# A change to a kernel

A Trainium2 kernel in raw Bass. Each change is traced through the code before it is run; then its result is given, and at the end why.

## The inputs

The reference program's inputs, by name, type and shape:

~~~text
x: float32 [8, 512, 512]
ctx_1024: float32 [8, 120, 512]
L0_xattn_Wk: float32 [512, 512]
L0_xattn_Wv: float32 [512, 512]
L0_xattn_bv: float32 [512]
L0_xattn_Wq: float32 [512, 512]
L0_xattn_bq: float32 [512]
L0_xattn_Wo: float32 [512, 512]
L0_xattn_bo: float32 [512]
L0_ffn_Wg: float32 [512, 8]
L0_ffn_bg: float32 [8]
L0_ffn_W1: float32 [8, 512, 512]
L0_ffn_b1: float32 [8, 512]
L0_ffn_W2: float32 [8, 512, 512]
L0_ffn_b2: float32 [8, 512]
~~~

## The kernel

This version passes the check below. Parts that the changes do not touch are left out, as marked.

~~~python
import concourse.bass as bass
from concourse import mybir
from contextlib import ExitStack
F32 = mybir.dt.float32
F16 = mybir.dt.float16
I32 = mybir.dt.int32
ALU = mybir.AluOpType
ACT = mybir.ActivationFunctionType
AX = mybir.AxisListType
P = 128
D = 512
C = D // P
B = 8
S = 512
K = 120
E = 8
T = B * S
EM = E + 1
EPS = 1e-5
SCALE = float(D) ** -0.5
NT = T // P
U = 8
G = 4
NTURN = NT // U
ROW = D + 4
# ... lines 26 to 28 left out
R = 8
# ... lines 30 to 37 left out
BIAS_LO = 32
# ... lines 39 to 48 left out
NW = 2 * C
WSCALE = 64.0
NEARLY = E - 2
GAP = 2
M = 2
NM = 4
# ... lines 55 to 63 left out
    def __init__(self, sem, base=0):
        self.sem, self.base, self.n = sem, base, 0
# ... lines 66 to 100 left out
def build(nc, x, ctx_in, Wk, Wv, bv, Wq, bq, Wo, bo, Wg, bg, W1, b1, W2, b2, out):
# ... lines 102 to 106 left out
    with ctx:
        def sb(name, shape, dt=F32):
            return ctx.enter_context(nc.sbuf_tensor(name, shape, dt))
        def sem(name):
            return ctx.enter_context(nc.semaphore(name))
        wall = sb("expert_weights", [P, (E * NW + GAP) * D])
        w_split = wall[:, :].bitcast(F16)
        w_of = wall[:, GAP * D:].rearrange("p (e m n) -> p e m n", e=E, m=2)
        kv = sb("keys_values_then_rows_b2", [P, 2 * B * D + R * ROW - R * D])
        kvb = kv[:, 0:2 * B * D].rearrange("p (b m n) -> p b m n", b=B, m=2)
        work = sb("work", [P, U * ROW + 4 * D])
        bias_area = sb("key_bias_split_then_geluT", [P, B * P])
        bias_rows = bias_area[0:BIAS_LO + 1, 0:B * P // 2].bitcast(F16)
        val_gate = sb("value_gate_columns", [K, B * EM])
        split_area = sb("key_bias_then_xn2", [P, B * P])
        key_bias = split_area[0:1 + EM, :]
        b_stage = bias_area[0:BIAS_ROWS, 0:D]
        b_split = sb("b2_split", [BIAS_ROWS, D], F16)
        b1_cols = sb("b1_columns", [P, E, C])
        expert_hot = sb("expert_rows_one_hot", [BIAS_ROWS, E], F16)
        ident = sb("identity", [P, P])
        ones_f = sb("ones_f32", [P, P])
        ones_h = sb("ones_f16", [P, P], F16)
        before = sb("strictly_before", [P, P], F16)
        wg_sb = sb("gate_weights", [P, C, E])
        bg_bc = sb("gate_bias", [P, E])
        wg_mid = sb("gate_weights_centred", [P, C, EM])
        vg_bias = sb("value_gate_bias", [P, EM])
        base_row = sb("expert_base_rows", [P, E])
        first_pick = sb("first_pick_rank", [P, E])
# ... lines 137 to 142 stand in the diff
        stats = sb("stats", [P, U, 6])
        mv1 = sb("mean_var_x", [P, NT, 2])
        sum_sq = sb("square_sums_x1", [P, U])
        squares = sb("squares_unused", [P, D], mybir.dt.bfloat16)
        ve1 = sb("var_eps_x", [P, NT])
        ve2 = sb("var_eps_x1", [P, U])
# ... lines 149 to 156 left out
        za = sb("gate_and_mean_from_x", [P, NT * EM])
        z = sb("gate_and_mean", [P, U, EM])
# ... lines 159 to 162 left out
        pick = sb("expert_one_hot", [P, G, E], F16)
        picks = sb("group_picks", [P, E], F16)
        seen = sb("picks_seen", [P, 2, E], F16)
# ... lines 166 to 176 left out
        early_v = sb("early_table_scratch", [P, NE * E + 2 * NE])
        rows = work[:, 0:U * ROW].rearrange("p (u r) -> p u r", u=U)
        rest = U * ROW
        xn = work[:, rest:rest + D]
        xnT = [work[:, rest + D * n:rest + D * (n + 1)].rearrange("p (c t) -> p c t", c=C) for n in (1, 2)]
        prob = [work[:, rest + 3 * D + P * n:rest + 3 * D + P * n + K] for n in range(2)]
# ... lines 183 to 190 stand in the diff
        xm = w_of[:, NEARLY - 2, :, :].rearrange("p m n -> p (m n)").rearrange("p (u n) -> p u n", u=M * NM)
        xs = w_of[:, E - 1, :, :].rearrange("p m n -> p (m n)").rearrange("p (u n) -> p u n", u=U)
        wk_sb, wq_sb = (w_of[:, 7, m, :].rearrange("p (c n) -> p c n", c=C) for m in range(2))
        wv_sb, wo_sb = (w_of[:, 5, m, :].rearrange("p (c n) -> p c n", c=C) for m in range(2))
        ov = w_of[:, 7, 1, :].bitcast(F16).rearrange("p (h c n) -> p h c n", h=2, c=C)
        ctxT = w_of[:, 6, :, :].rearrange("p m n -> p (m n)")[:, 0:C * B * K].bitcast(F16)\
            .rearrange("p (h c s) -> p h c s", h=2, c=C)
        rrow = [kv[:, ROW * r:ROW * (r + 1)] for r in range(R)]
# ... lines 199 to 201 left out
        xn2_in = [work[:, rest:rest + D], split_area[:, D:2 * D]]
        xn2_turned = split_area[:, 0:D]
        hid = [work[:, rest + D:rest + 2 * D], work[:, D:2 * D]]
        hid_early = kv[:, b2_at + 4 * D:b2_at + 5 * D]
        hid_turned = [work[:, rest + 3 * D:rest + 4 * D], work[:, 2 * D:3 * D]]
        hid_turned_early = kv[:, b2_at + 5 * D:b2_at + 6 * D]
        hid_in = [work[:, rest + 2 * D:rest + 3 * D], work[:, 0:D]]
        hid_in_early = kv[:, b2_at + 3 * D:b2_at + 4 * D]
        x2T = [w_split[:, E * NW * 2 * D + 2 * D * n:E * NW * 2 * D + 2 * D * (n + 1)].rearrange("p (k t) -> p k t", t=P)
               for n in range(2)]
        gelT = [bias_area[:, D * n:D * (n + 1)].bitcast(F16).rearrange("p (k t) -> p k t", t=P) for n in range(2)]
        xn_of = [xn, split_area[:, D:2 * D]]
        xn2_early = [kv[:, b2_at + D * n:b2_at + D * (n + 1)] for n in range(2)]
        ge_at = b2_at + 2 * D
        ge = kv[:, ge_at:ge_at + NJL * E].rearrange("p (j e) -> p j e", j=NJL)
        tv = kv[:, ge_at + NJL * E:ge_at + NJL * (E + 4)].rearrange("p (v j) -> p v j", v=4)
# ... lines 218 to 225 left out
        def hid_in_of(t):
            return hid_in_early if t.half and isinstance(t.j, int) and t.j < NE - 3 else hid_in[t.half]
        bank = [ctx.enter_context(nc.psum_tensor(f"bank{n}", [P, D], F32)) for n in range(8)]
        ranks = bank[1][:, 0:G * E]
        early_ends = bank[1][:, P:P + E]
        ends = bank[1][:, 0:E]
# ... lines 232 to 237 stand in the diff
        high_done = sem("weights_hi_done")
        low_done = sem("weights_lo_done")
        pool_split = sem("weights_split_by_pool")
        b1_in = sem("b1_loaded")
        b_in = sem("b2_loaded")
        b_high = sem("b2_hi_done")
# ... lines 244 to 249 left out
        dve_seq = sem("vector_sequence")
        pool_waits = sem("pool_waits_passed")
        sp_waits = sem("sync_waits_passed")
        pre_mm = sem("preparation_products")
        pre_act = sem("preparation_copies_act")
        rows_split = sem("row_weights_split_parts")
        bias_parts = sem("key_bias_split_parts")
        pre_dve = sem("preparation_copies_dve")
        xg_in = [sem(f"x_group_loaded_{g}") for g in range(NM)]
# ... lines 259 to 308 left out
            else:
                eng.wait_ge(low_done, shared(n) + 1)
        jobs = []
        def job(eng, count=1):
            jobs.extend([eng] * count)
            return len(jobs) - count
# ... lines 315 to 333 stand in the diff
        def copied(eng, n):
            if jobs[n] != "both":
                eng.wait_ge(pre_act if jobs[n] == "act" else pre_dve, copies(jobs[n], n))
            else:
                eng.wait_ge(pre_dve, copies("dve", n))
        def each_step(eng, step, first, end, head=None):
# ... lines 340 to 350 left out
        def _(sp):
            def chunked(w):
                return w.rearrange("(c p) n -> p c n", p=P)
            def load_expert(e, loaded):
                for m, w in enumerate((W1, W2)):
                    sp.dma_start(wall[:, bass.ds((e * NW + m * C + GAP) * D, C * D)].rearrange("p (c n) -> p c n", c=C),
                                 w[bass.ds(e, 1)].rearrange("e (p c) n -> p (e c) n", c=C)).then_inc(loaded, 16)
            for c in range(C):
                sp.dma_start(wk_sb[:, c, :], chunked(Wk)[:, c, :]).then_inc(wkq_in[c], 16)
                sp.dma_start(wq_sb[:, c, :], chunked(Wq)[:, c, :]).then_inc(wkq_in[c], 16)
            def load_group(n):
                g = n % NM
# ... lines 363 to 380 stand in the diff
            def load_x(t, u):
                need(sp, x1_done, 2 * t - 2 * U + 2)
                sp.dma_start(xs[:, u, :], x_rows[bass.ds(t * P, P), :]).then_inc(x_in[u], 16)
            for u in range(U):
                if u == C:
                    load_expert(NEARLY - 1, w_early[NEARLY - 1])
                    sp.wait_ge(pre_mm, NJOBS)
                    sp.wait_ge(pre_dve, copies("dve"))
                    sp.wait_ge(bias_parts, 2)
# ... lines 390 to 392 left out
            load_expert(E - 2, w_late)
# ... lines 394 to 472 left out
        def _(pool):
            seq = Count(pool_seq)
            def link(ins):
                seq.inc(ins)
                pool.wait_ge(pool_seq, seq.value)
# ... lines 478 to 480 left out
            nc.gpsimd.memset(key_bias, 0.0).then_inc(consts, 1)
            nc.gpsimd.memset(bias_rows, 0.0).then_inc(consts, 1)
# ... lines 483 to 505 left out
            nc.gpsimd.memset(wg_mid[:, :, E], -1.0 / D).then_inc(consts, 1)
# ... lines 507 to 511 left out
            def split(n):
                pool.wait_ge(w_early[n // NW], 32)
                if n >= GAP:
                    split_by(pool, n - GAP)
                src = wall[:, (n + GAP) * D:(n + GAP + 1) * D]
                hi, lo = (w_split[:, n * 2 * D + D * h:n * 2 * D + D * (h + 1)] for h in range(2))
# ... lines 518 to 523 stand in the diff
            link(nc.gpsimd.tensor_scalar(ve1[:, :], mv1[:, :, 1], EPS, 1.0, ALU.add, ALU.mult))
            link(nc.gpsimd.tensor_tensor(rstd1[:, :], ve1[:, :], half[:, :], ALU.pow))
            link(nc.gpsimd.tensor_scalar(negm1[:, :], mv1[:, :, 0], -1.0, 0.0, ALU.mult, ALU.add))
            nc.gpsimd.tensor_scalar(za[:, :].rearrange("p (t e) -> p t e", t=NT)[:, :, E], negm1[:, :], 1.0, 0.0, ALU.mult,
                                    ALU.add).then_inc(scal1, 1)
            nc.gpsimd.tensor_tensor(nmr1[:, :], negm1[:, :], rstd1[:, :], ALU.mult).then_inc(scal1, 1)
            nc.gpsimd.tensor_tensor(std1[:, :], ve1[:, :], rstd1[:, :], ALU.mult).then_inc(scal1, 1)
            for e in range(E + 1):
                pool.dma_start(routed[SPAN * e:SPAN * e + P, :], pad_row).then_inc(pad_out, 16)
            pool.wait_ge(pre_mm, NJOBS)
            pool.wait_ge(pre_dve, copies("dve"))
            link(nc.gpsimd.iota(ids, pattern=[[P, U]], base=0, channel_multiplier=1))
            def scale(c, n, g):
                gs = slice(G * g, G * (g + 1))
                wait_apart(pool, stats2, G * n + G, pool_waits)
                c.inc(nc.gpsimd.tensor_scalar(ve2[:, gs], sum_sq[:, gs], 1.0 / D, EPS, ALU.mult, ALU.add))
# ... lines 540 to 542 left out
                c.inc(nc.gpsimd.tensor_scalar(rows[:, gs, D], z[:, gs, E], -1.0, 0.0, ALU.mult, ALU.add))
                c.inc(nc.gpsimd.tensor_scalar(negm2[:, gs], z[:, gs, E], 1.0, 0.0, ALU.mult, ALU.add))
                c.inc(nc.gpsimd.tensor_tensor(zs[:, :, :], z[:, gs, 0:E],
                                              rows[:, gs, D + 1].unsqueeze(2).to_broadcast([P, G, E]), ALU.mult))
                wait_apart(pool, pool_seq, c.value, pool_waits)
                nc.gpsimd.tensor_tensor(zl[:, :, :], zs[:, :, :], bg_bc[:, :].unsqueeze(1).to_broadcast([P, G, E]),
                                        ALU.add).then_inc(scal2, 1)
# ... lines 550 to 565 left out
            pool.wait_ge(ld["bg"], 16)
# ... lines 567 to 572 left out
            def residual(t):
# ... lines 574 to 583 left out
                nc.gpsimd.tensor_tensor(row[:, 0:D], row[:, 0:D], kv[:, bass.ds(ex + b2_at, D)],
                                        ALU.add).then_inc(res_ready, 1)
# ... lines 586 to 611 left out
        def _(act):
            chunk_rows = "(c p) -> c p"
            act.dma_start(brow12[0:C, :], bq.rearrange(chunk_rows, p=P)).then_inc(ld["bias"], 16)
            act.dma_start(brow12[C:2 * C, :], bv.rearrange(chunk_rows, p=P)).then_inc(ld["bias"], 16)
            act.dma_start(brow12[2 * C:3 * C, :], bo.rearrange(chunk_rows, p=P)).then_inc(ld["bias"], 16)
            act.dma_start(wg_sb[:, :, :], Wg.rearrange("(c p) e -> p c e", p=P)).then_inc(ld["wg"], 16)
            act.dma_start(b1_cols[:, :, :], b1.rearrange("e (p c) -> p e c", c=C)).then_inc(b1_in, 16)
            def copy(n, dst, src, scale=1.0):
                assert jobs[n] in ("act", "both")
                act.wait_ge(pre_mm, n + 1)
                nc.scalar.activation(dst, src, ACT.Copy, scale=scale).then_inc(pre_act, 1)
            def high(n):
                if n >= GAP:
# ... lines 625 to 664 stand in the diff
                copy(n, key_bias.rearrange("o (b k) -> o b k", b=B)[:, 4 * h:4 * h + 4, 0:K],
                     bank[n % 8][0:1 + EM, 0:4 * K].rearrange("p (b k) -> p b k", b=4), 1.0 / WSCALE)
            act.wait_ge(pre_act, copies("act", J_KB + 1))
            nc.scalar.activation(bias_rows[0:1, :], key_bias[0:1, :], ACT.Copy).then_inc(bias_parts, 1)
            def high_of(e):
                act.wait_ge(w_early[e], 32)
                for n in range(e * NW, (e + 1) * NW):
                    high(n)
            high_of(NEARLY - 3)
            high_of(NEARLY - 2)
            def normalise(t, j, turn):
                last = isinstance(t, int) and t >= NT - U
                act.wait_ge(x_last_in[j] if last else x_in[j], 16 if last else turn * 16 + 16)
                need(act, tx_done, t - 1)
                src = xs2[j] if last else xs[:, j, :]
                nc.scalar.activation(xn_of[t % 2], src, ACT.Identity, bias=nmr1[:, bass.ds(t, 1)],
                                     scale=rstd1[:, bass.ds(t, 1)]).then_inc(xn_ready, 1)
            def xT(t, j):
                act.wait_ge(tx_done, t + 1)
                need(act, s_done, t - 1)
                nc.scalar.activation(xnT[j % 2], bank[0][:, :].rearrange("p (c t) -> p c t", c=C),
                                     ACT.Copy).then_inc(xT_done, 1)
# ... lines 687 to 709 left out
            act.wait_ge(pre_mm, J_VG + 1)
            act.wait_ge(bias_parts, 2)
            step(-1, U - 1, -1)
            high_of(NEARLY - 1)
            act.wait_ge(pre_mm, NJOBS)
            for k in range(0, NT):
                step(k, k % U, k // U)
                for n in HIGH_AT.get(k, ()):
                    if n == NEARLY * NW:
                        act.wait_ge(w_late, 32)
                    if n >= (E - 1) * NW:
                        act.wait_ge(w_last[n % NW], 16)
                    high(n)
            def x2_high(t):
                act.wait_ge(x2t_done, t.j + 1)
                if isinstance(t.j, int) and t.j < 2:
                    act.wait_ge(low_done, shared(E * NW - 1 + t.j))
                need(act, h_done, t.j - 1)
                nc.scalar.activation(x2T[t.half][:, 0:C, :], xn2_turned.rearrange("p (c t) -> p c t", c=C),
                                     ACT.Copy).then_inc(x2h_done, 1)
            def copy_hidden(t):
# ... lines 731 to 734 left out
                nc.scalar.activation(hid_of(t), bank[UP_BANK[t.half]][:, :], ACT.Copy, scale=1.0 / WSCALE).then_inc(hc_done, 1)
# ... lines 736 to 743 left out
            def g_high(t):
                act.wait_ge(g_done, C * t.j + C)
                need(act, y_done, t.j - 1)
                nc.scalar.activation(gelT[t.half][:, 0:C, :], hid_turned_of(t).rearrange("p (c t) -> p c t", c=C),
                                     ACT.Copy).then_inc(gh_done, 1)
            def copy_bias(n):
                act.wait_ge(bc_mm, n + 1)
                nc.scalar.activation(kv[:, b2_at + D * n:b2_at + D * (n + 1)], bank[SPREAD_BANK[n % 3]][:, :], ACT.Copy,
                                     scale=1.0 / WSCALE).then_inc(bc_done, 1)
# ... lines 753 to 788 left out
        def _(dve):
            seq = Count(dve_seq)
            def link(ins):
                seq.inc(ins)
                dve.wait_ge(dve_seq, seq.value)
            def ready(n):
                assert jobs[n] == "dve"
                dve.wait_ge(pre_mm, n + 1)
            def low_part(n, a, src, scale=1.0):
                assert jobs[n] == "both"
                dve.wait_ge(pre_act, copies("act", n))
                nc.vector.scalar_tensor_tensor(a[1], src, scale, a[0], ALU.mult, ALU.subtract).then_inc(pre_dve, 1)
            def moments_of_x(n):
                dve.wait_ge(xg_in[n % NM], 16 * (n // NM + 1))
                for u in range(M):
                    seq.inc(nc.vector.bn_stats(stats[:, u, :], xm[:, M * (n % NM) + u, :]))
                dve.wait_ge(dve_seq, seq.value)
# ... lines 806 to 814 stand in the diff
            dve.wait_ge(pre_dve, copies("dve", J_BIAS))
            n = J_GSUM
            ready(n)
# ... lines 818 to 827 stand in the diff
                                               WSCALE, w_split[:, bass.ds(n * 2 * D, D)], ALU.mult,
# ... lines 829 to 874 stand in the diff
            dve.wait_ge(scal1, 3)
            def pick_experts(c, n, g):
                def link(ins):
                    c.inc(ins)
                    dve.wait_ge(dve_seq, c.value)
                def over_e(a):
                    return a.unsqueeze(2).to_broadcast([P, G, E])
                def over_t(a):
                    return a.unsqueeze(1).to_broadcast([P, G, E])
# ... lines 884 to 886 left out
                link(nc.vector.tensor_tensor(zt[:, :, :], zt[:, :, :], over_t(first_pick[:, :]), ALU.mult))
# ... lines 888 to 890 left out
            def place(c, n, g):
                gs = slice(G * g, G * (g + 1))
                def link(ins):
                    c.inc(ins)
                    dve.wait_ge(dve_seq, c.value)
# ... lines 896 to 898 left out
                with nc.allow_low_precision(reason="row numbers and counts below 64 are exact"):
                    nc.vector.tensor_reduce(slot_i[:, gs], zt[:, :, :], AX.X, ALU.add).then_inc(slotted, 1)
# ... lines 901 to 903 left out
            def read_scores(t, j):
                dve.wait_ge(s_done, t + 1)
                nc.vector.tensor_scalar(za[:, bass.ds(t * EM, E)], bank[2 + j % 2][:, K:P], std1[:, bass.ds(t, 1)], None,
                                        ALU.mult).then_inc(s_read, 1)
                nc.vector.tensor_reduce(negmax[:, j:j + 1], bank[2 + j % 2][:, 0:K], AX.X, ALU.max,
                                        negate=True).then_inc(s_read, 1)
            def pT(t, j):
                dve.wait_ge(pt_done, t + 1)
                need(dve, pv_done, t - 1)
                nc.vector.tensor_copy(probT[j % 2], bank[4 + j % 2][0:K, 0:P]).then_inc(pT_done, 1)
            def mixed(c, t, j, turn):
                dve.wait_ge(exp_done, t + 1)
                c.inc(nc.vector.reciprocal(rinv[:, j:j + 1], rowsum[:, j:j + 1]))
                dve.wait_ge(dve_seq, c.value)
                dve.wait_ge(pv_done, t + 1)
                nc.vector.scalar_tensor_tensor(z[:, j, :], bank[4 + j % 2][:, P:P + EM], rinv[:, j:j + 1],
                                               za[:, bass.ds(t * EM, EM)], ALU.mult, ALU.add).then_inc(x1_done, 1)
                need(dve, sent[j], 16 * turn)
                x_of = xs2[j] if isinstance(t, int) and t >= NT - U else xs[:, j, :]
                nc.vector.scalar_tensor_tensor(rows[:, j, 0:D], bank[6 + j % 2][:, :], rinv[:, j:j + 1],
                                               x_of, ALU.mult, ALU.add).then_inc(x1_done, 1)
# ... lines 925 to 943 left out
            def x2_low(t):
                dve.wait_ge(x2h_done, t.j + 1)
                nc.vector.tensor_tensor(x2T[t.half][:, C:2 * C, :], xn2_turned.rearrange("p (c t) -> p c t", c=C),
                                        x2T[t.half][:, 0:C, :], ALU.subtract).then_inc(x2l_done, 1)
# ... lines 948 to 963 left out
            def early_table():
# ... lines 965 to 973 left out
                nc.vector.scalar_tensor_tensor(table[:, 0, 0:NE], jota[:, 0:NE], float(P), tv_e[:, 1, :], ALU.mult,
                                               ALU.add).then_inc(early_tabled, 1)
                nc.vector.tensor_scalar(table[:, 1, 0:NE], tv_e[:, 0, :], float(E - 1), float(NW * 2 * D), ALU.min,
                                        ALU.mult).then_inc(early_tabled, 1)
                nc.vector.tensor_scalar(early_ex[:, :], tv_e[:, 0, :], float(E - 1), 1.0, ALU.min,
                                        ALU.mult).then_inc(early_tabled, 1)
                nc.vector.tensor_scalar(table[:, 3, 0:NE], tv_e[:, 0, :], float(E - 1), float(C), ALU.min,
                                        ALU.mult).then_inc(early_tabled, 1)
# ... lines 982 to 1009 left out
            def g_low(t):
                dve.wait_ge(gh_done, t.j + 1)
                nc.vector.tensor_tensor(gelT[t.half][:, C:2 * C, :], hid_turned_of(t).rearrange("p (c t) -> p c t", c=C),
                                        gelT[t.half][:, 0:C, :], ALU.subtract).then_inc(gl_done, 1)
            def finish(t):
                dve.wait_ge(y_done, t.j + 1)
                dve.wait_ge(res_ready, t.j + 1)
                nc.vector.scalar_tensor_tensor(rrow[t.buf][:, 0:D], bank[DOWN_BANK[t.half]][:, :], 1.0 / WSCALE,
                                               rrow[t.buf][:, 0:D], ALU.mult, ALU.add).then_inc(out_done, 1)
# ... lines 1019 to 1062 left out
            nc.vector.scalar_tensor_tensor(table[:, 0, NE:NJ], tv[:, 1, :], float(DUMMY), tv[:, 2, :], ALU.add,
                                           ALU.add).then_inc(tabled, 1)
            for n, width in ((1, NW * 2 * D), (2, D), (3, C)):
                nc.vector.tensor_scalar(table[:, n, NE:NJ], tv[:, 0, :], float(E - 1), float(width), ALU.min,
                                        ALU.mult).then_inc(tabled, 1)
# ... lines 1068 to 1078 left out
            each_step(dve, step, 5, NJ + 4)
        @block.tensor
        def _(pe):
            mm = nc.tensor.matmul
            PARTS = ((0, 0), (0, 1), (1, 0))
            def free(n):
# ... lines 1085 to 1096 stand in the diff
            nc.tensor.transpose(bank[n % 8][:, 0:3 * C], brow12[:, :], ident[0:3 * C, 0:3 * C]).then_inc(pre_mm, 1)
            pe.wait_ge(ld["wg"], 16)
            n = J_GSUM
# ... lines 1100 to 1112 stand in the diff
                free(n)
                if b % 4 == 0:
                    pe.wait_ge(ctx_half[b // 4], 16)
                for c in range(C):
# ... lines 1117 to 1129 stand in the diff
            free(J_WOG)
            bq_cols = [bcol[:, e:e + 1] for e in range(C)]
            wg_cols = [wg_mid[:, e, :] for e in range(C)]
            for k in range(C):
# ... lines 1134 to 1179 stand in the diff
                n = J_KB + h
                free(n)
                for k in range(C):
                    for u, v in PARTS:
                        last = mm(bank[n % 8][0:1 + EM, 0:4 * K], row_split[:, u, k, :],
# ... lines 1185 to 1208 stand in the diff
            def transpose_x(t, j):
                pe.wait_ge(xn_ready, t + 1)
                need(pe, xT_done, t)
                for c in range(C):
                    last = nc.tensor.transpose(bank[0][:, P * c:P * (c + 1)], xn_of[t % 2][:, P * c:P * (c + 1)],
                                               ident[:, :])
                last.then_inc(tx_done, 1)
            def scores(t, j, b):
                pe.wait_ge(xT_done, t + 1)
                for c in range(C):
                    mm(bank[2 + j % 2][:, 0:P], xnT[j % 2][:, c, :], kv[:, bass.ds(b * (2 * D) + c * P, P)],
                       start=(c == 0), stop=False)
                mm(bank[2 + j % 2][:, 0:P], ones_h[0:BIAS_LO + 1, :], bias_rows[:, bass.ds(b * P, P)],
                   start=False, stop=True).then_inc(s_done, 1)
            def transpose_p(t, j):
                pe.wait_ge(exp_done, t + 1)
                need(pe, x1_done, 2 * t - 3)
                nc.tensor.transpose(bank[4 + j % 2][0:K, 0:P], prob[j % 2], ident[:, :]).then_inc(pt_done, 1)
            def mix(t, j, b):
                pe.wait_ge(pT_done, t + 1)
                need(pe, x1_done, 2 * t - 2)
                mm(bank[4 + j % 2][:, P:P + EM], probT[j % 2], val_gate[:, bass.ds(b * EM, EM)], start=True, stop=True)
# ... lines 1231 to 1264 left out
            def product(o, a, first, begun=False):
# ... lines 1266 to 1269 left out
                for c in range(C):
                    last = mm(o, a[:, C + c, :], w_split[:, bass.ds(first + 2 * c * D, D)], start=False, stop=(c == C - 1))
# ... lines 1272 to 1312 left out
            pe.wait_ge(low_done, shared(E * NW))
# ... lines 1314 to 1327 left out
            mm(ends, ones_h[:, :], seen[:, 0, :], start=True, stop=True).then_inc(counted, 1)
# ... lines 1329 to 1375 left out
~~~

## The check

Each version is built for the chip and then run in the instruction-level simulator with its race detector on. The run must end, and the outputs must be finite and agree with the reference within bounds. A version can fail by a data race, a semaphore race, a deadlock, NaN or inf, wrong values, a read of memory that it has not written, or a refusal by the build. The simulator fills memory that was never written with NaN and refuses most reads of bytes that still belong to an earlier tile.

## Change 1, to the kernel above

~~~diff
--- before.py
+++ after.py
@@ -137,6 +137,7 @@
         half = sb("minus_half", [P, NT])
         brow12 = sb("bias_rows", [3 * C, P])
         bcol = sb("bias_columns", [P, 3 * C])
+        bv_split = sb("value_bias_split", [P, 2, C], F16)
         wo_gate = sb("wo_gate", [P, C, EM])
         row_weights = sb("row_weights", [P, C, 1 + EM])
         row_split = sb("row_weights_split", [P, 2, C, 1 + EM], F16)
@@ -183,8 +184,9 @@
         probT = [work[0:K, rest + 3 * D + 2 * P + P * n:rest + 3 * D + 2 * P + P * (n + 1)] for n in range(2)]
         ctx_nat = work[:, 0:B * D].rearrange("p (b n) -> p b n", b=B)
         kq = work[:, rest:rest + C * D].bitcast(F16).rearrange("p (h c n) -> p h c n", h=2, c=C)
-        woT = kvb[:, 0:C, 1, :]
-        bv_bc, bo_cb = (work[:, C * D + D * n:C * D + D * (n + 1)].rearrange("p (c t) -> p c t", c=C) for n in range(2))
+        wk_split, wq_split = (w_of[:, 1, m, :].bitcast(F16).rearrange("p (h c n) -> p h c n", h=2, c=C) for m in range(2))
+        wv_split = work[:, 0:C * D].bitcast(F16).rearrange("p (h c n) -> p h c n", h=2, c=C)
+        woT = kv[:, 0:2 * C * D].bitcast(F16).rearrange("p (c m h n) -> p m h c n", c=C, m=2, h=2)[:, 1]
         val_bias = work[:, C * D + 2 * D:C * D + 3 * D]
         bo_bc = kvb[:, B - 2, 1, :]
         pad_row = kv[:, (2 * B - 1) * D:(2 * B - 1) * D + ROW]
@@ -232,6 +234,10 @@
         ld = {n: sem(f"loaded_{n}") for n in ("wv", "wo", "wg", "bias", "bo", "bg")}
         ctx_half = [sem(f"ctx_half_{h}_loaded") for h in range(2)]
         wkq_in = [sem(f"wk_wq_chunk_{c}_loaded") for c in range(C)]
+        wkq_high = sem("wk_wq_hi_done")
+        wkq_low = sem("wk_wq_lo_done")
+        wv_parts = sem("wv_chunks_split")
+        bv_parts = sem("value_bias_split_parts")
         w_early = [sem(f"expert_{e}_loaded") for e in range(NEARLY)]
         w_late = sem("expert_6_loaded")
         w_last = [sem(f"last_expert_chunk_{n}_loaded") for n in range(NW)]
@@ -315,19 +321,19 @@
         J_KQ = job("both", C)
         J_BIAS = job("dve")
         J_GSUM = job("dve")
-        J_WOT = job("act", C)
         J_CTX = job("both", B)
+        J_WOT = job("both", C)
+        J_KEYS = job("act", 2 * C)
         J_OV = job("both", C)
         J_U = job("act")
         J_WOG = job("act")
-        J_KEYS = [job("act") for _ in range(C)]
+        J_VB = job("dve")
         J_WVG = job("act")
-        J_KEYS += [job("act") for _ in range(C)]
-        J_VB = job("dve")
         J_VGB = job("dve")
         J_KB = job("act", 2)
+        J_VAL = [job("dve")]
         J_VG = job("dve")
-        J_VAL = job("dve", B)
+        J_VAL += [job("dve") for _ in range(B - 1)]
         NJOBS = len(jobs)
         def copies(who, n=NJOBS - 1):
             return sum(1 for w in jobs[:n + 1] if w in (who, "both"))
@@ -363,18 +369,19 @@
                 need(sp, stats1, M * (n - NM + 1))
                 sp.dma_start(xm[:, M * g:M * (g + 1), :],
                              x_rows[P * M * n:P * M * (n + 1), :].rearrange("(t p) d -> p t d", p=P)).then_inc(xg_in[g], 16)
-            sp.dma_start(wo_sb, chunked(Wo)).then_inc(ld["wo"], 16)
             for h in range(2):
                 sp.dma_start(ctx_nat[0:K, 4 * h:4 * h + 4, :],
                              ctx_in[4 * h:4 * h + 4].rearrange("b k d -> k b d")).then_inc(ctx_half[h], 16)
+            sp.dma_start(wo_sb, chunked(Wo)).then_inc(ld["wo"], 16)
             sp.dma_start(wv_sb, chunked(Wv)).then_inc(ld["wv"], 16)
             for n in range(NM):
                 load_group(n)
+            load_expert(0, w_early[0])
             for n in range(NM, NT // M):
-                if n % NM == 0 and n // NM <= NEARLY - 2:
-                    load_expert(n // NM - 1, w_early[n // NM - 1])
                 load_group(n)
-            load_expert(3, w_early[3])
+            sp.wait_ge(pre_mm, J_KQ + C)
+            for e in range(1, NEARLY - 2):
+                load_expert(e, w_early[e])
             sp.wait_ge(stats1, NT)
             load_expert(NEARLY - 2, w_early[NEARLY - 2])
             sp.wait_ge(pre_mm, J_WVG + 1)
@@ -518,6 +525,13 @@
                 link(nc.gpsimd.tensor_scalar(src, src, WSCALE, 1.0, ALU.mult, ALU.mult))
                 link(nc.gpsimd.tensor_scalar(hi, src, 1.0, 0.0, ALU.mult, ALU.add))
                 nc.gpsimd.tensor_tensor(lo, src, hi, ALU.subtract).then_inc(pool_split, 1)
+            pool.wait_ge(ld["wv"], 16)
+            pool.wait_ge(pre_mm, J_CTX + B)
+            for e in range(C):
+                link(nc.gpsimd.tensor_scalar(wv_sb[:, e, :], wv_sb[:, e, :], WSCALE, 1.0, ALU.mult, ALU.mult))
+                link(nc.gpsimd.tensor_scalar(wv_split[:, 0, e, :], wv_sb[:, e, :], 1.0, 0.0, ALU.mult, ALU.add))
+                nc.gpsimd.tensor_tensor(wv_split[:, 1, e, :], wv_sb[:, e, :], wv_split[:, 0, e, :], ALU.subtract)\
+                    .then_inc(wv_parts, 1)
             for n in POOL_UNITS:
                 split(n)
             pool.wait_ge(stats1, NT)
@@ -625,40 +639,46 @@
                     split_by(act, n - GAP)
                 nc.scalar.activation(w_split[:, bass.ds(n * 2 * D, D)], wall[:, bass.ds((n + GAP) * D, D)],
                                      ACT.Copy, scale=WSCALE).then_inc(high_done, 1)
+            for c in range(C):
+                act.wait_ge(wkq_in[c], 32)
+                for part, w in ((wk_split, wk_sb), (wq_split, wq_sb)):
+                    nc.scalar.activation(part[:, 0, c, :], w[:, c, :], ACT.Copy, scale=WSCALE).then_inc(wkq_high, 1)
             for k in range(C):
                 n = J_KQ + k
-                copy(n, kq[:, 0, k, :], bank[n % 8][:, :], WSCALE)
-            for k in range(C):
-                n = J_WOT + k
-                copy(n, woT[:, k, :], bank[n % 8][:, :])
+                copy(n, kq[:, 0, k, :], bank[n % 8][:, :], 1.0 / WSCALE)
             for b in range(B):
                 n = J_CTX + b
                 copy(n, ctxT[:, 0, :, K * b:K * (b + 1)], bank[n % 8][:, 0:C * K].rearrange("p (c s) -> p c s", c=C))
+            for k in range(C):
+                n = J_WOT + k
+                copy(n, woT[:, 0, k, :], bank[n % 8][:, :], WSCALE)
             act.dma_start(bo_bc, bo.partition_broadcast(P)).then_inc(ld["bo"], 16)
             act.dma_start(bg_bc[:, :], bg.partition_broadcast(P)).then_inc(ld["bg"], 16)
+            for m in range(2 * C):
+                n = J_KEYS + m
+                h, c = m // C, m % C
+                dst = kvb[:, 4 * h:4 * h + 4, 0, P * c:P * c + K]
+                copy(n, dst, bank[n % 8][:, 0:4 * K].rearrange("p (b k) -> p b k", b=4), SCALE / WSCALE)
             for k in range(C):
                 n = J_OV + k
-                copy(n, ov[:, 0, k, :], bank[n % 8][:, :], WSCALE)
-                if k == C - 1:
-                    n = J_U
-                    copy(n, row_weights[:, :, 0], bank[n % 8][:, 0:C], SCALE)
-                    n = J_WOG
-                    copy(n, wo_gate[:, :, :], bank[n % 8][:, 0:C * EM].rearrange("p (c e) -> p c e", c=C))
-            for m in range(2 * C):
-                if m == C:
-                    n = J_WVG
-                    copy(n, row_weights[:, :, 1:1 + EM], bank[n % 8][:, 0:C * EM].rearrange("p (c e) -> p c e", c=C))
-                    act.wait_ge(pre_act, copies("act", J_WVG))
-                    nc.scalar.activation(row_split[:, 0, :, :], row_weights[:, :, :], ACT.Copy, scale=WSCALE)\
-                        .then_inc(rows_split, 1)
-                n = J_KEYS[m]
-                c, h = m // 2, m % 2
-                dst = kvb[:, 4 * h:4 * h + 4, 0, P * c:P * c + K]
-                copy(n, dst, bank[n % 8][:, 0:4 * K].rearrange("p (b k) -> p b k", b=4), SCALE / WSCALE)
-                if m % C == 0:
-                    act.wait_ge(w_early[1 + m // C], 32)
-                for q in range(2):
-                    high(NW + 2 * m + q)
+                copy(n, ov[:, 0, k, :], bank[n % 8][:, :], 1.0 / WSCALE)
+                if k == 1:
+                    act.wait_ge(w_early[1], 32)
+                    for m in range(C):
+                        high(NW + m)
+            n = J_U
+            copy(n, row_weights[:, :, 0], bank[n % 8][:, 0:C], SCALE)
+            n = J_WOG
+            copy(n, wo_gate[:, :, :], bank[n % 8][:, 0:C * EM].rearrange("p (c e) -> p c e", c=C))
+            for m in range(C, NW):
+                high(NW + m)
+            n = J_WVG
+            copy(n, row_weights[:, :, 1:1 + EM], bank[n % 8][:, 0:C * EM].rearrange("p (c e) -> p c e", c=C), 1.0 / WSCALE)
+            act.wait_ge(pre_act, copies("act", J_WVG))
+            nc.scalar.activation(row_split[:, 0, :, :], row_weights[:, :, :], ACT.Copy, scale=WSCALE).then_inc(rows_split, 1)
+            act.wait_ge(w_early[2], 32)
+            for m in range(NW):
+                high(2 * NW + m)
             act.wait_ge(consts, NCONST)
             for h in range(2):
                 n = J_KB + h
@@ -806,9 +826,14 @@
                 for u in range(M):
                     nc.vector.bn_aggr(mv1[:, M * n + u, :], stats[:, u, :]).then_inc(stats1, 1)
                 dve.wait_ge(stats1, M * (n + 1))
+            for c in range(C):
+                for m, (part, w) in enumerate(((wk_split, wk_sb), (wq_split, wq_sb))):
+                    dve.wait_ge(wkq_high, 2 * c + m + 1)
+                    nc.vector.scalar_tensor_tensor(part[:, 1, c, :], w[:, c, :], WSCALE, part[:, 0, c, :], ALU.mult,
+                                                   ALU.subtract).then_inc(wkq_low, 1)
             for k in range(C):
                 n = J_KQ + k
-                low_part(n, [kq[:, h, k, :] for h in range(2)], bank[n % 8][:, :], WSCALE)
+                low_part(n, [kq[:, h, k, :] for h in range(2)], bank[n % 8][:, :], 1.0 / WSCALE)
             n = J_BIAS
             ready(n)
             nc.vector.tensor_copy(bcol[:, :], bank[n % 8][:, 0:3 * C]).then_inc(pre_dve, 1)
@@ -818,10 +843,17 @@
             dve.wait_ge(ld["wg"], 16)
             nc.vector.scalar_tensor_tensor(wg_mid[:, :, 0:E], bank[n % 8][:, 0:E].unsqueeze(1).to_broadcast([P, C, E]),
                                            -1.0 / D, wg_sb[:, :, :], ALU.mult, ALU.add).then_inc(pre_dve, 1)
+            nc.vector.tensor_scalar(bv_split[:, 0, :], bcol[:, C:2 * C], WSCALE, None, ALU.mult).then_inc(bv_parts, 1)
+            dve.wait_ge(bv_parts, 1)
+            nc.vector.scalar_tensor_tensor(bv_split[:, 1, :], bcol[:, C:2 * C], WSCALE, bv_split[:, 0, :], ALU.mult,
+                                           ALU.subtract).then_inc(bv_parts, 1)
             for b in range(B):
                 n = J_CTX + b
                 low_part(n, [ctxT[:, h, :, K * b:K * (b + 1)] for h in range(2)],
                      bank[n % 8][:, 0:C * K].rearrange("p (c s) -> p c s", c=C))
+            for k in range(C):
+                n = J_WOT + k
+                low_part(n, [woT[:, h, k, :] for h in range(2)], bank[n % 8][:, :], WSCALE)
             def low(n):
                 dve.wait_ge(high_done, shared(n) + 1)
                 nc.vector.scalar_tensor_tensor(w_split[:, bass.ds(n * 2 * D + D, D)], wall[:, bass.ds((n + GAP) * D, D)],
@@ -829,46 +861,50 @@
                                                ALU.subtract).then_inc(low_done, 1)
             for n in range(0, NT // M):
                 moments_of_x(n)
-                if n == 3:
-                    dve.wait_ge(pre_mm, J_CTX + B)
-                    link(nc.vector.tensor_copy(bv_bc, bcol[:, C:2 * C].unsqueeze(2).to_broadcast([P, C, P])))
-                    link(nc.vector.tensor_copy(bo_cb, bcol[:, 2 * C:3 * C].unsqueeze(2).to_broadcast([P, C, P])))
-                if 3 <= n < 3 + C:
-                    k = n - 3
-                    low_part(J_OV + k, [ov[:, h, k, :] for h in range(2)], bank[(J_OV + k) % 8][:, :], WSCALE)
-            for n in range(NW, 3 * NW):
-                low(n)
-                if n == NW + 9:
-                    dve.wait_ge(rows_split, 1)
-                    nc.vector.scalar_tensor_tensor(row_split[:, 1, :, :], row_weights[:, :, :], WSCALE,
-                                                   row_split[:, 0, :, :], ALU.mult, ALU.subtract)\
-                        .then_inc(rows_split, 1)
+            def ov_low(k):
+                low_part(J_OV + k, [ov[:, h, k, :] for h in range(2)], bank[(J_OV + k) % 8][:, :], 1.0 / WSCALE)
+            ov_low(0)
+            ov_low(1)
+            for m in range(C):
+                low(NW + m)
+            ov_low(2)
+            ov_low(3)
+            for m in range(C, NW):
+                low(NW + m)
+            n = J_VB
+            ready(n)
+            dve.wait_ge(ld["bo"], 16)
+            nc.vector.scalar_tensor_tensor(val_bias, bank[n % 8][:, :], 1.0 / (WSCALE * WSCALE), bo_bc, ALU.mult, ALU.add)\
+                .then_inc(pre_dve, 1)
+            dve.wait_ge(rows_split, 1)
+            nc.vector.scalar_tensor_tensor(row_split[:, 1, :, :], row_weights[:, :, :], WSCALE, row_split[:, 0, :, :],
+                                           ALU.mult, ALU.subtract).then_inc(rows_split, 1)
             for c in range(C):
                 link(nc.vector.tensor_copy(kvb[:, :, 0, P * c + K:P * (c + 1)],
                                            wg_mid[:, c:c + 1, 0:E].to_broadcast([P, B, E])))
-            n = J_VB
-            ready(n)
-            dve.wait_ge(ld["bo"], 16)
-            nc.vector.tensor_tensor(val_bias, bank[n % 8][:, :], bo_bc, ALU.add).then_inc(pre_dve, 1)
             n = J_VGB
             ready(n)
             nc.vector.tensor_copy(vg_bias[:, :], bank[n % 8][:, 0:EM]).then_inc(pre_dve, 1)
             dve.wait_ge(pre_dve, copies("dve", J_VGB))
-            n = J_VG
-            ready(n)
-            nc.vector.tensor_tensor(val_gate[:, :].rearrange("p (b e) -> p b e", b=B),
-                                    bank[n % 8][0:K, 0:B * (1 + EM)].rearrange("p (b e) -> p b e", b=B)[:, :, 1:1 + EM],
-                                    vg_bias[0:K, :].unsqueeze(1).to_broadcast([K, B, EM]), ALU.add).then_inc(pre_dve, 1)
-            dve.wait_ge(bias_parts, 1)
-            nc.vector.tensor_tensor(bias_rows[BIAS_LO:BIAS_LO + 1, :], key_bias[0:1, :], bias_rows[0:1, :], ALU.subtract)\
-                .then_inc(bias_parts, 1)
+            for m in range(NW):
+                low(2 * NW + m)
             for b in range(B):
-                n = J_VAL + b
+                n = J_VAL[b]
                 ready(n)
                 if b == B - 1:
                     dve.wait_ge(pad_out, 16 * (E + 1))
                 nc.vector.scalar_tensor_tensor(kvb[0:K, b, 1, :], bank[n % 8][0:K, :], 1.0 / WSCALE,
                                                val_bias[0:K, :], ALU.mult, ALU.add).then_inc(pre_dve, 1)
+                if b == 0:
+                    n = J_VG
+                    ready(n)
+                    nc.vector.tensor_tensor(val_gate[:, :].rearrange("p (b e) -> p b e", b=B),
+                                            bank[n % 8][0:K, 0:B * (1 + EM)].rearrange("p (b e) -> p b e", b=B)[:, :, 1:1 + EM],
+                                            vg_bias[0:K, :].unsqueeze(1).to_broadcast([K, B, EM]), ALU.add)\
+                        .then_inc(pre_dve, 1)
+                    dve.wait_ge(bias_parts, 1)
+                    nc.vector.tensor_tensor(bias_rows[BIAS_LO:BIAS_LO + 1, :], key_bias[0:1, :], bias_rows[0:1, :],
+                                            ALU.subtract).then_inc(bias_parts, 1)
                 for m in range(3):
                     low((NEARLY - 3) * NW + 3 * b + m)
             dve.wait_ge(ld["bg"], 16)
@@ -1085,12 +1121,15 @@
                 if n >= 8:
                     copied(pe, n - 8)
             for e in range(C):
-                pe.wait_ge(wkq_in[e], 32)
-                for k in range(C):
-                    last = mm(bank[(J_KQ + k) % 8][:, :], wk_sb[:, e, P * k:P * (k + 1)], wq_sb[:, e, :],
-                              start=(e == 0), stop=(e == C - 1))
-                    if e == C - 1:
-                        last.then_inc(pre_mm, 1)
+                pe.wait_ge(wkq_high, 2 * e + 2)
+                for u, v in ((0, 0), (1, 0), (0, 1)):
+                    if u + v:
+                        pe.wait_ge(wkq_low, 2 * e + 1 + v)
+                    for k in range(C):
+                        last = mm(bank[(J_KQ + k) % 8][:, :], wk_split[:, u, e, P * k:P * (k + 1)], wq_split[:, v, e, :],
+                                  start=(e == 0 and u + v == 0), stop=(e == C - 1 and v == 1))
+                        if e == C - 1 and v == 1:
+                            last.then_inc(pre_mm, 1)
             pe.wait_ge(consts, NCONST)
             pe.wait_ge(ld["bias"], 48)
             n = J_BIAS
@@ -1100,13 +1139,14 @@
             for e in range(C):
                 last = mm(bank[n % 8][:, 0:E], ones_f[:, :], wg_sb[:, e, :], start=(e == 0), stop=(e == C - 1))
             last.then_inc(pre_mm, 1)
-            pe.wait_ge(ld["wo"], 16)
-            for k in range(C):
-                n = J_WOT + k
+            for b in range(B):
+                n = J_CTX + b
                 free(n)
+                if b % 4 == 0:
+                    pe.wait_ge(ctx_half[b // 4], 16)
                 for c in range(C):
-                    last = nc.tensor.transpose(bank[n % 8][:, P * c:P * (c + 1)], wo_sb[:, c, P * k:P * (k + 1)],
-                                               ident[:, :])
+                    last = nc.tensor.transpose(bank[n % 8][:, K * c:K * (c + 1)], ctx_nat[0:K, b, P * c:P * (c + 1)],
+                                               ident[0:K, 0:K])
                 last.then_inc(pre_mm, 1)
             for b in range(B):
                 n = J_CTX + b
@@ -1117,13 +1157,35 @@
                     last = nc.tensor.transpose(bank[n % 8][:, K * c:K * (c + 1)], ctx_nat[0:K, b, P * c:P * (c + 1)],
                                                ident[0:K, 0:K])
                 last.then_inc(pre_mm, 1)
+            pe.wait_ge(ld["wo"], 16)
+            for k in range(C):
+                n = J_WOT + k
+                free(n)
+                for c in range(C):
+                    last = nc.tensor.transpose(bank[n % 8][:, P * c:P * (c + 1)], wo_sb[:, c, P * k:P * (k + 1)],
+                                               ident[:, :])
+                last.then_inc(pre_mm, 1)
             def small(n, i, w, cols, width):
                 k, e = i // C, i % C
                 return mm(bank[n % 8][:, width * k:width * (k + 1)], w[:, e, P * k:P * (k + 1)], cols[e],
                           start=(e == 0), stop=(e == C - 1))
-            pe.wait_ge(ld["wv"], 16)
+            for k in range(C):
+                copied(pe, J_KQ + k)
+            for h in range(2):
+                for b in range(4 * h, 4 * h + 4):
+                    copied(pe, J_CTX + b)
+                for c in range(C):
+                    n = J_KEYS + C * h + c
+                    free(n)
+                    for k in range(C):
+                        for u, v in PARTS:
+                            last = mm(bank[n % 8][:, 0:4 * K], kq[:, u, k, P * c:P * (c + 1)],
+                                      ctxT[:, v, k, 4 * K * h:4 * K * (h + 1)],
+                                      start=(k == 0 and u + v == 0), stop=(k == C - 1 and u == 1))
+                    last.then_inc(pre_mm, 1)
             for k in range(C):
                 copied(pe, J_WOT + k)
+            pe.wait_ge(wv_parts, C)
             copied(pe, J_BIAS)
             copied(pe, J_GSUM)
             free(J_U)
@@ -1134,46 +1196,37 @@
                 n = J_OV + k
                 free(n)
                 for e in range(C):
-                    last = mm(bank[n % 8][:, :], wv_sb[:, e, P * k:P * (k + 1)], woT[:, e, :],
-                              start=(e == 0), stop=(e == C - 1))
+                    for u, v in PARTS:
+                        last = mm(bank[n % 8][:, :], wv_split[:, u, e, P * k:P * (k + 1)], woT[:, v, e, :],
+                                  start=(e == 0 and u + v == 0), stop=(e == C - 1 and u == 1))
                     last_u = small(J_U, C * k + e, wk_sb, bq_cols, 1)
                     last_wog = small(J_WOG, C * k + e, wo_sb, wg_cols, EM)
                 last.then_inc(pre_mm, 1)
             last_u.then_inc(pre_mm, 1)
             last_wog.then_inc(pre_mm, 1)
-            for k in range(C):
-                copied(pe, J_KQ + k)
-            for b in range(B):
-                copied(pe, J_CTX + b)
-            copied(pe, J_WOG)
-            free(J_WVG)
-            wo_cols = [wo_gate[:, e, :] for e in range(C)]
-            for c in range(C):
-                for h in range(2):
-                    n = J_KEYS[2 * c + h]
-                    free(n)
-                    for k in range(C):
-                        for u, v in PARTS:
-                            last = mm(bank[n % 8][:, 0:4 * K], kq[:, u, k, P * c:P * (c + 1)],
-                                      ctxT[:, v, k, 4 * K * h:4 * K * (h + 1)],
-                                      start=(k == 0 and u + v == 0), stop=(k == C - 1 and u == 1))
-                        if c < C // 2:
-                            last_wvg = small(J_WVG, C * (2 * c + h) + k, wv_sb, wo_cols, EM)
-                    last.then_inc(pre_mm, 1)
-                    if 2 * c + h == C - 1:
-                        last_wvg.then_inc(pre_mm, 1)
             n = J_VB
             free(n)
-            pe.wait_ge(dve_seq, 4 * M + 2)
+            pe.wait_ge(bv_parts, 2)
             for e in range(C):
-                last = mm(bank[n % 8][:, :], bv_bc[:, e, :], woT[:, e, :], start=(e == 0), stop=(e == C - 1))
+                for u, v in PARTS:
+                    last = mm(bank[n % 8][:, :], bv_split[:, u, e:e + 1].to_broadcast([P, P]), woT[:, v, e, :],
+                              start=(e == 0 and u + v == 0), stop=(e == C - 1 and u == 1))
+            last.then_inc(pre_mm, 1)
+            n = J_WVG
+            free(n)
+            copied(pe, J_WOG)
+            wo_cols = [wo_gate[:, e, :] for e in range(C)]
+            for i in range(C * C):
+                last = small(n, i, wv_sb, wo_cols, EM)
             last.then_inc(pre_mm, 1)
             n = J_VGB
             free(n)
             for e in range(C):
-                mm(bank[n % 8][:, 0:EM], bv_bc[:, e, :], wo_gate[:, e, :], start=(e == 0), stop=False)
+                mm(bank[n % 8][:, 0:EM], bcol[:, C + e:C + e + 1].to_broadcast([P, P]), wo_gate[:, e, :],
+                   start=(e == 0), stop=False)
             for e in range(C):
-                last = mm(bank[n % 8][:, 0:EM], bo_cb[:, e, :], wg_mid[:, e, :], start=False, stop=(e == C - 1))
+                last = mm(bank[n % 8][:, 0:EM], bcol[:, 2 * C + e:2 * C + e + 1].to_broadcast([P, P]), wg_mid[:, e, :],
+                          start=False, stop=(e == C - 1))
             last.then_inc(pre_mm, 1)
             pe.wait_ge(rows_split, 2)
             for h in range(2):
@@ -1185,24 +1238,25 @@
                                   ctxT[:, v, k, 4 * K * h:4 * K * (h + 1)],
                                   start=(k == 0 and u + v == 0), stop=(k == C - 1 and u == 1))
                 last.then_inc(pre_mm, 1)
-            n = J_VG
-            free(n)
-            for h in range(2):
-                copied(pe, J_KB + h)
-            for b in range(B):
-                last = nc.tensor.transpose(bank[n % 8][0:K, (1 + EM) * b:(1 + EM) * (b + 1)], key_bias[:, P * b:P * b + K],
-                                           ident[0:1 + EM, 0:1 + EM])
-            last.then_inc(pre_mm, 1)
             for k in range(C):
                 copied(pe, J_OV + k)
             for b in range(B):
-                n = J_VAL + b
+                n = J_VAL[b]
                 free(n)
                 for k in range(C):
                     for u, v in PARTS:
                         last = mm(bank[n % 8][0:K, :], ctxT[:, u, k, K * b:K * (b + 1)], ov[:, v, k, :],
                                   start=(k == 0 and u + v == 0), stop=(k == C - 1 and u == 1))
                 last.then_inc(pre_mm, 1)
+                if b == 0:
+                    n = J_VG
+                    free(n)
+                    for h in range(2):
+                        copied(pe, J_KB + h)
+                    for q in range(B):
+                        last = nc.tensor.transpose(bank[n % 8][0:K, (1 + EM) * q:(1 + EM) * (q + 1)],
+                                                   key_bias[:, P * q:P * q + K], ident[0:1 + EM, 0:1 + EM])
+                    last.then_inc(pre_mm, 1)
             pe.wait_ge(pre_act, copies("act"))
             pe.wait_ge(pre_dve, copies("dve"))
             pe.wait_ge(bias_parts, 2)
~~~

### Trace

1. The diff, hunk by hunk.
- Line 137: new SBUF tensor `bv_split` [P, 2, C] in F16.
- Line 183: `wk_split`, `wq_split` are placed in `w_of[:, 1]`, and `wv_split` in `work[:, 0:C * D]`. `woT` becomes an F16 pair in `kv`. `bv_bc` and `bo_cb` go.
- Line 232: semaphores `wkq_high`, `wkq_low`, `wv_parts`, `bv_parts`.
- Line 315: the job order changes, and `J_WOT` becomes "both".
- Line 363: SP load order; expert 1 and later wait on `pre_mm`.
- Line 518: Pool splits Wv into `wv_split`.
- Line 625: ACT order and scales.
- Line 806: DVE low parts of Wk and Wq.
- Line 818: `bv_split`, and low parts of `woT`.
- Line 829: DVE order for OV, VB, VG and VAL.
- Line 1085: PE KQ products in three parts.
- Line 1100: the PE block after J_GSUM changes from WOT to CTX.
- Line 1117: WOT is added after the CTX block, followed by KEYS.
- Line 1134: OV, VB, WVG, VGB.
- Line 1185: VG moves inside the VAL loop.

2. Job numbers. `jobs = []` precedes the list, so J_KQ = 0..3, J_BIAS = 4, J_GSUM = 5, J_CTX = 6..13, J_WOT = 14..17, J_KEYS = 18..25, J_OV = 26..29, J_U = 30, J_WOG = 31, J_VB = 32, J_WVG = 33, J_VGB = 34, J_KB = 35..36, J_VAL[0] = 37, J_VG = 38, J_VAL[1..7] = 39..45. NJOBS = 46. Job n uses `bank[n % 8]`, and its readers wait `pre_mm >= n + 1`. PE must therefore issue exactly one increment per job, in this order.

3. KQ on PE. For e = 0 the wait is `wkq_high` 2, then `wkq_low` 2 for (1,0) is not the value: the expression is 2e + 1 + v. So (1,0) needs 1 (the Wk low part) and (0,1) needs 2 (the Wq low part). For e = 3 the values are 8, 7 and 8, against eight increments from each writer. DVE waits `2 * c + m + 1` for each high part. `start` is set only at e = 0, (0,0), and each k has its own bank 0..3. The four increments bring `pre_mm` to 4. BIAS and GSUM bring it to 6. This agrees with step 2.

4. CTX on PE. Does the job run once? The line-1100 hunk turns the old WOT block into `for b in range(B): n = J_CTX + b`, `free(n)`, the `ctx_half` wait, the transposes from `ctx_nat`, and `last.then_inc(pre_mm, 1)`. Its last two lines are unchanged context: `for b in range(B):` and `n = J_CTX + b`. The printed kernel continues from there with `free(n)`, `if b % 4 == 0:`, `pe.wait_ge(ctx_half[b // 4], 16)` and `for c in range(C):`. The line-1117 hunk opens with the transposes and `last.then_inc(pre_mm, 1)`, again as context. That old loop is nowhere removed, so the CTX loop is issued twice.

5. First loop by hand: b = 0 has n = 6 and bank 6; b = 1 has bank 7; b = 2 has n = 8, `free` waits `copied(0)`, bank 0; b = 7 has n = 13, waits `copied(5)`, bank 5. `pre_mm` goes from 6 to 14. At b = 7 the highest PE wait is `pre_dve >= 6`, which covers KQ, BIAS and GSUM. No CTX copy is covered.

6. Second loop: b = 0 has n = 6; `free` tests `if n >= 8`, so nothing is waited for. PE transposes into `bank[6][:, 0:K]` and onward. The readers of bank 6 are ACT, `copy(6, ctxT[:, 0, ...], bank[6])`, gated only by `pre_mm >= 7`, and DVE `low_part(6, ...)`, gated by `pre_act`. Could any PE wait stand after those reads? For b = 0..7 the second loop asks only for `copied(0)` to `copied(5)`, already met, and the `ctx_half` waits, already met. No path leads from ACT's or DVE's read of bank 6 to the second PE write of bank 6. The bytes rewritten may equal the old ones, but the accesses are unordered. The Trainium skill's PSUM page says two engines on one bank and quadrant at once collide, reads included. Banks 7 and 0..5 repeat this for b = 1..7.

7. The Pool split adds a second conflict. Pool waits `pre_mm >= J_CTX + B` = 14, reached at the end of the first loop, then writes `wv_split` over `work[:, 0:2048]`. `ctx_nat` occupies `work[:, 0:4096]`, with b = 0..3 in columns 0..2047. The second loop still reads `ctx_nat[0:K, 0..3, ...]` there, on partitions 0..119, with nothing between. Pool's `ld["wv"]` wait only orders Pool after a load. An SBUF race is thus open too, and CTX values could be overwritten while read.

8. Later counts. After the second loop `pre_mm` is 22, where 14 is expected. ACT `copy(14, woT[:, 0, 0, :], bank[6])` waits 15, met by the second loop's b = 0, so it reads transposed context as Wo transposed. WOT's own PE write at k = 0 waits `copied(14 - 8)` = job 6 only, so it also races with that early read. Every later job's reader is released eight increments early; wrong values would follow.

9. Can it hang instead? `pre_mm` waits are all `>=` and only run early. PE's waits depend on ACT and DVE copies, which run early as well. No cycle shows. The SP waits `pre_mm >= J_KQ + C` = 4 and `J_WVG + 1` = 34 are both reached.

10. Remaining places, briefly. `woT` in F16: c steps 2048 halves, which is 1024 floats, so [:, 1] sits in `kvb[:, 0:C, 1, :]`, apart from the key halves in `[..., 0, ...]`. `wk_split` is 4096 halves in 2048 floats of expert 1; SP loads that expert only after `pre_mm` 4, the end of KQ. `bv_split` is read after `bv_parts` 2, which DVE reaches with two increments, the second after a wait on the first. `val_bias` at columns 3072..3583 overlaps `ctx_nat` b = 6, but is written after J_VB's count, which by the shift of step 8 is also loose. `bcol` in VGB is read after `copied(pe, J_BIAS)`. The broadcast `[P, P]` weight operands step 0 in the free dimension, and dim 0 still steps partitions.

11. Weighing. The bank-6 conflict (PE's second write against ACT's and DVE's reads) is unordered on every schedule and is met earliest. The `work` conflict follows it, then the early WOT reads and wrong values. A build refusal or a hang is not seen. The forecast is that the race detector reports a data race on the CTX banks.

Verdict before the run: it fails with a data race (chance of passing: 3 in 100).

### Result

The version failed with a data race.

~~~text
PsumBankConflict: PSUM bank conflict (core 0): PE WRITE(bank6) and the earlier Activation READ(bank6) both use PSUM bank 6, partitions 0-31, and nothing orders them: the earlier instruction is Activation instruction #18 and engine PE is only synchronized with Activation instructions through #17.
Prior Instruction I-2080 : ACT Activation wait:S[preparation_products]>=7 out=[dt.float16@expert_weights_set+51200:[[67584, 128], [960, 4], [1, 120]]] in=[dt.float32@bank6_set:[[512, 128], [1, 480]], 0, 1, 0] func=ActivationFunctionType.Copy  update:S[preparation_copies_act]++1
Current Instruction I-5329 :  PE Matmult wait:S[ctx_half_0_loaded]>=16 out=[dt.float32@bank6_set:[[512, 128], [1, 120]]] in=[dt.float32@identity_set:[[128, 120], [1, 120]], dt.float32@work_set:[[6176, 120], [1, 128]]] start_tensor_calc=True stop_tensor_calc=True is_transpose=True tile_size=(128, 128) tile_position=(0, 0) 
~~~

## Trying a fix

Steps 4 to 6 found this: I-5329 is the second CTX loop's write for b = 0 into bank 6, and I-2080 is ACT's copy of job 6, waiting for 7. PE knows Activation only through #17. A repair must issue CTX once, keeping the loop before WOT.

~~~diff
--- before.py
+++ after.py
@@ -1149,13 +1149,4 @@
                                                ident[0:K, 0:K])
                 last.then_inc(pre_mm, 1)
-            for b in range(B):
-                n = J_CTX + b
-                free(n)
-                if b % 4 == 0:
-                    pe.wait_ge(ctx_half[b // 4], 16)
-                for c in range(C):
-                    last = nc.tensor.transpose(bank[n % 8][:, K * c:K * (c + 1)], ctx_nat[0:K, b, P * c:P * (c + 1)],
-                                               ident[0:K, 0:K])
-                last.then_inc(pre_mm, 1)
             pe.wait_ge(ld["wo"], 16)
             for k in range(C):
~~~

With one CTX loop, pre_mm reaches 14 only when all eight contexts are transposed, so Pool's write of wv_split follows the last read of ctx_nat, and each later job has its own count up to 46. The copy orders on ACT and DVE match the job list, and no wait cycle shows. The remaining risk is a hidden fault in the new overlays or in left-out lines such as POOL_UNITS; a pass is likely. Chance of passing: 85 in 100.

The patched version passed the check.

The pass confirms that, with the second loop gone, the race detector finds no race and the run ends with values in bounds; the patched version was not run on a chip. The patch cures the fault and adds no wait. It gives up no part of the change: CTX still comes before WOT. The other hunks were tested only together, so none is proven alone. The try's remark on `POOL_UNITS` rests on left-out lines.

## Why change 1 failed

Deciding rule, from the code and the message: a PE write into a bank must be ordered after another engine's earlier read of the same bank and quadrant, by a direct wait or through a chain of waits. Before the change CTX held jobs 10 to 17 and ran once, so `free(n)` waited for job n - 8 each time.

A run on a chip could be harmed. The PSUM page of the Trainium skill says that a TensorE write overlapping a ScalarE read of one bank and quadrant raises `PSUM_COLLISION`, and colliding reads mostly return wrong data. Not run on a chip.

The trace in hindsight. Steps 4 to 6 decided it: the loop kept as context, n = 6, and no wait in `free` below job 8.

The recount agrees: 46 jobs, `pre_mm` at 14 after the first loop and 22 after the second, and `copied(5)` needing `pre_dve` 6.

The message settles the ACT half of step 6. The DVE half, the `work` conflict of step 7 and the early WOT read of step 8 were not reported, so the failing run does not confirm them. By the code the patched version has none of them: Pool's wait for 14 then follows the last read of `ctx_nat`, and count 15 comes from WOT itself. Step 8 is too sure where it says that ACT's copy of job 14 reads transposed context: WOT's write at k = 0 waits only for job 6, so it may come before or after that copy. The copy can read the wrong bytes but need not. The pass supports step 10's checks in the simulator. The failing run stopped at the race and did not test step 9; the patched version ran to its end, so its waits form no cycle there.

To carry over. When a change moves a block of matmuls or transposes, read the context lines between hunks to see whether the old copy is still issued, and count the increments per job. `free(n)` waits for job n - 8 at most, so it does not protect a second pass over any of jobs 6 to 13: for 6 and 7 it waits for nothing, and for 8 to 13 it waits for copies that are already done.
